# A change to a kernel

A Trainium2 kernel in raw Bass. Each change is traced through the code before it is run; then its result is given, and at the end why.

## The inputs

From the reference program:

~~~python
kernel_name = 'mk_recurrent_d2_jaxref_r8_93f330'
~~~

The reference program's inputs, by name, type and shape:

~~~text
L0_attn_x: float32 [32, 256, 128]
L0_attn_ln1_g: float32 [2, 128]
L0_attn_ln1_b: float32 [2, 128]
L0_attn_ln2_g: float32 [2, 128]
L0_attn_ln2_b: float32 [2, 128]
L0_attn_wq: float32 [2, 128, 128]
L0_attn_bq: float32 [2, 128]
L0_attn_wk: float32 [2, 128, 128]
L0_attn_bk: float32 [2, 128]
L0_attn_wv: float32 [2, 128, 128]
L0_attn_bv: float32 [2, 128]
L0_attn_wo: float32 [2, 128, 128]
L0_attn_w1: float32 [2, 128, 512]
L0_attn_b1: float32 [2, 512]
L0_attn_w2: float32 [2, 512, 128]
L0_ffn_router_w: float32 [64, 128]
L0_ffn_w_gate: float32 [64, 128, 96]
L0_ffn_w_up: float32 [64, 128, 96]
L0_ffn_w_down: float32 [64, 96, 128]
L0_ffn_ws_gate_up: float32 [128, 192]
L0_ffn_ws_down: float32 [96, 128]
L1_attn_Wq: float32 [128, 128]
L1_attn_bq: float32 [128]
L1_attn_Wk: float32 [2, 128, 128]
L1_attn_bk: float32 [2, 128]
L1_attn_Wv: float32 [2, 128, 128]
L1_attn_bv: float32 [2, 128]
L1_attn_Wo: float32 [128, 128]
L1_attn_bo: float32 [128]
L1_attn_ln_g: float32 [128]
L1_attn_ln_b: float32 [128]
L1_ffn_gate_w: float32 [128, 32]
L1_ffn_shared_gate_w: float32 [128, 256]
L1_ffn_shared_up_w: float32 [128, 256]
L1_ffn_shared_down_w: float32 [256, 128]
L1_ffn_routed_gate_w: float32 [32, 128, 256]
L1_ffn_routed_up_w: float32 [32, 128, 256]
L1_ffn_routed_down_w: float32 [32, 256, 128]
~~~

## The kernel

This version passes the check below. Parts that the changes do not touch are left out, as marked.

~~~python
from contextlib import ExitStack
import concourse.bass as bass
from concourse import mybir
F32 = mybir.dt.float32
BF16 = mybir.dt.bfloat16
I32 = mybir.dt.int32
U32 = mybir.dt.uint32
ALU = mybir.AluOpType
ACT = mybir.ActivationFunctionType
X_AXIS = mybir.AxisListType.X
P = 128
C = 128
B = 32
S = 256
# ... lines 15 to 28 left out
EPT = E0 // HALF
# ... lines 30 to 42 left out
def mixed_layers(nc, x, w0, cols, rows, rot, cst, ws, wsd, we0, wd0, w1, we1, out):
# ... lines 44 to 50 left out
    with ctx:
# ... lines 52 to 58 left out
        X = sb("X", [P, NT, C])
# ... lines 60 to 62 left out
        W0 = sb("W0", [P, DEPTH, 1536])
# ... lines 64 to 180 left out
        carrier = sb("carrier", [P, EPT + 1])
# ... lines 182 to 190 left out
        def layers():
# ... lines 192 to 205 left out
            with nc.Block() as block:
# ... lines 207 to 276 left out
                def _(pool):
# ... lines 278 to 335 left out
                    def carry_wait(n):
                        pool.tensor_tensor(carrier[:, n:n + 1], carrier[:, EPT:EPT + 1], carrier[:, EPT:EPT + 1], ALU.add)
# ... lines 338 to 388 left out
                    pool.memset(carrier[:, :], 0.0)
# ... lines 390 to 1196 left out
        def stage3(block):
# ... lines 1198 to 1213 left out
            end = [late([P, E1]) for _ in range(2)]
# ... lines 1215 to 1224 left out
            carrier = sb("carrier1", [P, 4])
# ... lines 1226 to 1254 left out
            class Step:
                def __init__(self, i, m, r):
# ... lines 1257 to 1260 left out
                    self.begin = not known or 0 <= i < HALF
                    self.cont = not known or 1 <= i <= HALF
                    self.end = not known or i >= 2
                    self.ahead = {0: r, -1: r - 1 + m, -2: r - 1, 2: r + 1, 4: r + 2}
                    self.known = known
                def placed_ahead(self, lag):
                    return not self.known or self.ahead[lag] > 0
            def steps(engine, step):
                for i in range(-2, 4):
                    step(Step(i, i % 2, i // 2))
                for i in range(4, HALF + 2):
                    step(Step(i, i % 2, i // 2))
            @block.sync
            def _(sp):
                def load(j, m):
                    sp.dma_start(xi[m], x_t[:, pair_tiles(j), :]).then_inc(ld[m], 16)
                    sp.dma_start(gv[m], ffn0_t[:, pair_tiles(j), :]).then_inc(ld[m], 16)
                def rows(k):
                    m = k.m
                    if k.placed_ahead(0):
                        for g in range(2):
                            sp.wait_ge(placed[m][g], 16 * TPU * k.ahead[0])
                    sp.dma_start(rb[m][:, :, :, R_X1:R_S1].rearrange("p g t c -> p (g t) c"),
                                 X[:, pair_tiles(k.i), :]).then_inc(row_in[m], 16)
                def step(k):
                    i = k.i
                    if k.rows:
                        sp.wait_ge(s["x1"], i + 3)
                        if not k.known or i + 4 < HALF:
                            load(i + 4, k.m)
                    if k.begin:
                        sp.dma_start(big[:, bass.ds(n_w * i, n_w)], we1[:, bass.ds(n_w * i, n_w)])\
                          .then_inc(we1_in, 16)
                        rows(k)
                for j in range(2):
                    load(j, j)
                steps(sp, step)
                sp.wait_ge(we1_in, 16 * HALF)
                for m in range(2):
                    sp.wait_ge(row_in[m], 8 * HALF)
                    for g in range(2):
                        sp.wait_ge(placed[m][g], 8 * TPU * HALF)
            @block.gpsimd
            def _(pool):
                pool.memset(carrier[:, :], 0.0)
                for m in range(2):
                    pool.memset(rb[m][:, :, :, R_KEY:R_X1], 0.0)
                pool.drain()
                def power(a, b, c, d, mean_var, part, n, done):
                    pool.tensor_tensor(a, mean_var[:, :, 1], EPS4[:, 0:a.shape[1]], ALU.add)
                    pool.tensor_scalar(b, mean_var[:, :, 0], -1.0, None, ALU.mult).then_inc(part, 1)
                    pool.wait_ge(part, 2 * n + 1)
                    pool.tensor_tensor(c, a, MHALF4[:, 0:a.shape[1]], ALU.pow).then_inc(part, 1)
                    pool.wait_ge(part, 2 * n + 2)
                    pool.tensor_tensor(d, b, c, ALU.mult).then_inc(done, 1)
                def rstd(p, g):
                    pool.wait_ge(s["stats"], 2 * p + g + 1)
                    power(ve[:, g, :], nm[:, g, :], rs[:, g, :], nr[:, g, :], mv[:, g, :, :], s["pw"], 2 * p + g, s["rstd"])
                def rstd_rows(j):
                    pool.wait_ge(s["statsA"], j + 1)
                    if not isinstance(j, int) or j:
                        pool.wait_ge(s["zA"], j)
                    power(veA, nmA, rsA, nrA, mvA, s["pwA"], j, s["rstdA"])
                def residual(j, m):
                    pool.wait_ge(s["gsil"], j + 1)
                    pool.wait_ge(s["top"], j - 1)
                    pool.tensor_tensor(gv[m], gv[m], X[:, pair_tiles(j), :], ALU.mult).then_inc(s["xm"], 1)
                    pool.wait_ge(s["xm"], j + 1)
                    pool.tensor_tensor(carrier[:, 0:1], carrier[:, 2:3], carrier[:, 3:4], ALU.add)
                    pool.tensor_tensor(X[:, pair_tiles(j), :], gv[m], xi[m], ALU.add).then_inc(s["x1"], 1)
                def key(k):
                    m = 1 - k.m
                    if k.placed_ahead(-1):
                        for g in range(2):
                            pool.wait_ge(placed[m][g], 16 * TPU * k.ahead[-1])
                    pool.tensor_copy(rb[m][:, :, :, R_KEY].rearrange("p g t -> p (g t)"),
                                     CST[:, bass.ds(C_TOKV + PT * (k.i - 1), PT)])
                def place(k, g):
                    p, m, r = k.i - 2, k.m, k.ahead[-2]
                    pool.wait_ge(s["idx"], p + 1)
                    pool.wait_ge(row_in[m], 16 * (r + 1))
# ... lines 1342 to 1348 stand in the diff
                                                    ap=ix[m][:, TPU * g + t:TPU * g + t + 1], axis=0),
                                                in_=rb[m][:, g, t, :], in_offset=None,
                                                bounds_check=SORTED_TILES * P - 1).then_inc(placed[m][g], 16)
                def step(k):
                    if k.end:
                        place(k, 0)
                    if k.rows and k.begin:
                        residual(k.i + 2, k.m)
                    if k.cont:
                        key(k)
                    if k.end:
                        place(k, 1)
                    if k.cont:
                        rstd(k.i - 1, 0)
                    if k.cont:
                        rstd(k.i - 1, 1)
                    if k.rows:
                        rstd_rows(k.i + 2)
                steps(pool, step)
            @block.tensor
            def _(pe):
                def project(i, m, g, b):
                    if isinstance(i, int) and i == 0:
                        pe.wait_ge(s["biases"], 1)
                    pe.wait_ge(s["xT"], 2 * i + g + 1)
                    for t in range(TPU):
                        xt = xT[m][:, g, t * P:(t + 1) * P]
                        pe.matmul(pb[2 * g + t], xt, W1[:, 0:4 * C], start=True, stop=False)
                        pe.matmul(pb[2 * g + t][:, 0:3 * C], ONES[:, :], b_parts[:, :], start=False, stop=True)
                        last = pe.matmul(pb[b][:, t * C:(t + 1) * C], xt, W1[:, 4 * C:5 * C], start=True, stop=True)
                    last.then_inc(s["proj"], 1)
                def hidden(p, m, g):
                    pe.wait_ge(s["qkb"], 2 * p + g + 1)
                    for n in range(2 * TPU):
                        last = pe.matmul(pb[2 * g + n // 2][:, n % 2 * S:(n % 2 + 1) * S],
                                         W1[:, W_SG + n * P:W_SG + (n + 1) * P], xT[m][:, g, :], start=True, stop=True)
                    last.then_inc(s["gu"], 1)
                def states(p, g):
                    pe.wait_ge(s["kn"], 2 * p + g + 1)
                    pe.wait_ge(s["z2"], 2 + 2 * (p - 1) + g + 1)
                    for k in range(2):
                        for t in range(TPU):
                            last = pe.matmul(pb[4 + g][:, k * C:(k + 1) * C], qkp[g][:, t, (k + 1) * C:(k + 2) * C],
                                             vv[g][:, t, k * C:(k + 1) * C], start=(t == 0), stop=(t == TPU - 1))
                    last.then_inc(s["states"], 1)
                def queries(p, g, b):
                    for t in range(TPU):
                        last = pe.transpose(pb[b][:, t * P:(t + 1) * P], qkp[g][:, t, 0:C], ident)
                    last.then_inc(s["qTp"], 1)
                def rows(j, m, g, b):
                    pe.wait_ge(s["zA"], j + 1)
                    for t in range(TPU):
                        last = pe.transpose(pb[b][:, S + t * P:S + (t + 1) * P], zA[m][:, TPU * g + t, :], ident)
                    last.then_inc(s["xTp"], 1)
                def logits(j, m):
                    pe.wait_ge(s["xT"], 2 * j + 2)
                    for g in range(2):
                        for t in range(TPU):
                            last = pe.matmul(logit_bank[:, TPU * g + t, :], xT[m][:, g, t * P:(t + 1) * P],
                                             W1[:, W_GATE:W_GATE + E1], start=True, stop=True)
                    last.then_inc(s["logits"], 1)
                def ranks(i, m):
                    pe.wait_ge(s["oh"], i + 1)
                    for t in range(PT):
                        pe.matmul(rank_bank[:, t, :], TRI[:, :], oh[:, m, t, :], start=True, stop=(t == 0))
                        for n in range(t):
                            pe.matmul(rank_bank[:, t, :], ONES[:, :], oh[:, m, n, :], start=False, stop=(n == t - 1))
                    for t in range(PT):
                        pe.matmul(count_bank, ONES[:, :], oh[:, m, t, :], start=(t == 0), stop=(t == PT - 1))
                def attention(p, g):
                    pe.wait_ge(s["qT"], 2 * p + g + 1)
                    pe.wait_ge(s["state"], 2 * p + g + 1)
                    for t in range(TPU):
                        last = pe.matmul(pb[4 + g][:, S + t * C:S + (t + 1) * C], qT[:, g, t * P:(t + 1) * P],
                                         stt_[g], start=True, stop=True)
                    last.then_inc(s["lin"], 1)
                def shared(p, g, b):
                    pe.wait_ge(s["hmul"], 2 * p + g + 1)
                    for t in range(TPU):
                        for n in range(2):
# ... lines 1429 to 1439 left out
                def step(k):
                    i, m, p = k.i, k.m, k.i - 1
                    if k.cont:
                        if k.end:
                            pe.wait_ge(s["sh"], 2 * p)
                        shared(p, 0, 6)
                    if k.end:
                        pe.wait_ge(s["s1"], 2 * p + 1)
                        turn(p - 1, 1, 7)
                    if k.begin:
                        if k.cont:
                            pe.wait_ge(s["sh"], 2 * p + 1)
                        project(i, m, 0, 6)
                    if k.end:
                        pe.wait_ge(s["zT"], 2 * p)
                        out(p - 1, 1, 7)
                    if k.cont:
                        states(p, 0)
                        pe.wait_ge(s["s1"], 2 * p + 2)
                    if k.begin:
                        pe.wait_ge(s["lg"], i + 1)
                    if k.cont:
# ... lines 1462 to 1464 left out
                    if k.cont:
# ... lines 1466 to 1469 left out
                    if k.cont:
# ... lines 1471 to 1473 left out
                    if k.cont:
                        attention(p, 0)
                    if k.begin:
                        if k.cont:
# ... lines 1478 to 1482 left out
                    if k.cont:
                        attention(p, 1)
                    if k.begin:
# ... lines 1486 to 1488 left out
                    if k.cont:
                        turn(p, 0, 7)
                        if k.begin:
                            pe.wait_ge(s["v1"], 2 * i + 2)
                        else:
                            pe.wait_ge(s["sh"], 2 * p + 1)
                        shared(p, 1, 6)
                    if k.begin:
                        hidden(i, m, 1)
                    if k.cont:
                        pe.wait_ge(s["zT"], 2 * p + 1)
                    if k.turn:
                        logits(i + 1, 1 - m)
                    if k.cont:
                        out(p, 0, 7)
                    if k.end and not k.cont:
                        pe.wait_ge(s["tef"], 1)
                        pe.matmul(pb[0][0:1, 0:P], tef[:, :], ident, start=True, stop=True).then_inc(s["table"], 1)
                steps(pe, step)
            @block.scalar
            def _(act):
                def rooted(i, g):
                    act.wait_ge(s["vb"], 2 * i + g + 1)
                    act.activation(qkp[g][:, :, :], ps[:, 2 * g:2 * g + 2, 0:3 * C], ACT.Silu).then_inc(s["qkb"], 1)
                def squared(g):
                    act.drain()
                    act.activation(sqb[g], qkp[g][:, :, :].rearrange("p t c -> p (t c)"), ACT.Square,
                                   bias=PHALF[:, 0:1]).then_inc(s["sq"], 1)
                def roots(i):
                    act.wait_ge(s["n2"], 2 * i + 2)
                    act.activation(n2[:, :, :], n2[:, :, :], ACT.Sqrt).then_inc(s["nrm"], 1)
                def gate(p, g):
                    act.wait_ge(s["gu"], 2 * p + g + 1)
                    act.activation(hid[g], pb[2 * g], ACT.Silu).then_inc(s["sgate"], 1)
                def queries(k, g, b):
                    if k.turn:
                        act.wait_ge(s["xTp"], 2 * (k.i + 1) + g + 1)
                    act.wait_ge(s["qTp"], 2 * (k.i - 1) + g + 1)
                    act.activation(qT[:, g, :], pb[b][:, half], ACT.Copy).then_inc(s["qT"], 1)
                def turned(j, m, g, b):
                    act.wait_ge(s["xTp"], 2 * j + g + 1)
                    act.activation(xT[m][:, g, :], pb[b][:, other], ACT.Copy).then_inc(s["xT"], 1)
                def row_room(k, lag, m, g):
                    if k.placed_ahead(lag):
                        act.wait_ge(placed[m][g], 16 * TPU * k.ahead[lag])
                def shared(k, g, b):
                    m = 1 - k.m
                    row_room(k, -1, m, g)
                    act.wait_ge(s["down"], 2 * (k.i - 1) + g + 1)
                    act.activation(rb[m][:, g, :, R_SH:ROWW], by_tile(pb[b][:, half]), ACT.Copy).then_inc(s["sh"], 1)
                def norm(p, g):
                    act.wait_ge(s["rstd"], 2 * p + g + 1)
                    for t in range(TPU):
                        last = act.activation(z2[:, g, t, :], pb[4 + g][:, S + t * C:S + (t + 1) * C], ACT.Identity,
                                              bias=nr[:, g, t:t + 1], scale=rs[:, g, t:t + 1])
                    last.then_inc(s["z2"], 1)
                def affine(p, g, b):
                    act.wait_ge(s["zTp"], 2 * p + g + 1)
                    act.activation(zT[:, g, :], pb[b][:, half], ACT.Identity, bias=lb, scale=ls).then_inc(s["zT"], 1)
                def gate_rows(k, lag):
                    m = k.m
                    act.wait_ge(ld[m], 32 * (k.ahead[lag] + 1))
                    act.activation(gv[m], gv[m], ACT.Silu).then_inc(s["gsil"], 1)
                def norm_rows(j, m):
                    act.wait_ge(s["rstdA"], j + 1)
                    for t in range(PT):
                        last = act.activation(zA[m][:, t, :], x1_flat[:, bass.ds(C * (PT * j + t), C)], ACT.Identity,
                                              bias=nrA[:, t:t + 1], scale=rsA[:, t:t + 1])
                    last.then_inc(s["zA"], 1)
                def score(i):
                    act.wait_ge(s["top"], i + 1)
                    act.activation(th, m8[:, :, 0], ACT.Tanh, scale=0.5)
                def weight():
                    act.activation(sc, th, ACT.Identity, bias=PHALF[:, 0:1], scale=0.5)
                def scaled(k):
                    m = 1 - k.m
                    for g in range(2):
                        row_room(k, -1, m, g)
                    for t in range(PT):
                        last = act.activation(rb[m][:, t // TPU, t % TPU, 0:C], zA[m][:, t, :], ACT.Identity,
                                              scale=sc[:, t:t + 1])
# ... lines 1570 to 1576 stand in the diff
                    if k.end:
                        affine(p - 1, 1, 7)
                    if k.cont:
                        gate(p, 1)
                    if k.rows:
                        gate_rows(k, 2)
                    if k.cont:
                        scaled(k)
                    act.drain()
                    if k.turn:
                        norm_rows(i + 1, 1 - m)
                    if k.cont:
                        queries(k, 0, 7)
                    if k.turn:
                        turned(i + 1, 1 - m, 0, 7)
                    if k.begin:
                        score(i)
                        rooted(i, 0)
                        squared(0)
                        weight()
                    if k.cont:
                        queries(k, 1, 7)
                    if k.turn:
                        turned(i + 1, 1 - m, 1, 7)
                    if k.cont:
                        norm(p, 0)
                    if k.begin:
                        rooted(i, 1)
# ... lines 1605 to 1610 stand in the diff
                        roots(i)
                act.activation(carrier_a[:, 1:2], PHALF[:, 0:1], ACT.Copy).then_inc(s["z2"], 2)
                steps(act, step)
            @block.vector
            def _(dve):
                ones = CST[:, C_ONE:C_ONE + E1]
                def of_all(row):
                    return row.unsqueeze(1).to_broadcast([P, PT, E1])
                def values(i, g, b):
                    dve.tensor_tensor(vv[g][:, :, C:2 * C], by_tile(pb[b][:, half]), b_v1, ALU.add).then_inc(s["v1"], 1)
                def bias(i, g):
                    dve.tensor_tensor(vv[g][:, :, 0:C], ps[:, 2 * g:2 * g + 2, 3 * C:4 * C], b_v0, ALU.add)\
                       .then_inc(s["vb"], 1)
                def squares(i, g):
                    dve.wait_ge(s["sq"], 2 * i + g + 1)
                    dve.tensor_reduce(n2[:, g, :], sqb[g].rearrange("p (h d) -> p h d", d=LD), X_AXIS, ALU.add)\
                       .then_inc(s["n2"], 1)
                def inverse(g):
                    dve.reciprocal(rn[:, g, :], n2[:, g, :])
                def normed(g):
                    f = qkp[g][:, :, :].rearrange("p t (h d) -> p (t h) d", d=LD)
                    dve.scalar_tensor_tensor(f, f, 0.5, rn[:, g, :].unsqueeze(2).to_broadcast([P, NG, LD]),
                                             ALU.add, ALU.mult).then_inc(s["kn"], 1)
                def gated(p, g):
                    dve.wait_ge(s["sgate"], 2 * p + g + 1)
                    dve.tensor_tensor(hid[g], pb[2 * g + 1], hid[g], ALU.mult).then_inc(s["hmul"], 1)
                def state_keys(p, g):
                    dve.wait_ge(s["states"], 2 * p + g + 1)
                    dve.tensor_tensor(st0[g], pb[4 + g][:, 0:C], CST[:, C_BLK:C_BLK + C], ALU.mult)
                def state(p, g):
                    dve.tensor_tensor(stt_[g], pb[4 + g][:, C:2 * C], st0[g], ALU.mult).then_inc(s["state"], 1)
                def stats(p, g):
                    dve.wait_ge(s["lin"], 2 * p + g + 1)
                    for t in range(TPU):
                        dve.bn_stats(st[:, g, t, :], pb[4 + g][:, S + t * C:S + (t + 1) * C])
                def moments(p, g):
                    for t in range(TPU):
                        last = dve.bn_aggr(mv[:, g, t, :], st[:, g, t, :])
                    last.then_inc(s["stats"], 1)
                def result(k, g, b):
                    m, p = k.m, k.i - 2
                    if k.placed_ahead(-2):
                        dve.wait_ge(placed[m][g], 16 * TPU * k.ahead[-2])
                    dve.wait_ge(s["wo"], 2 * p + g + 1)
                    dve.tensor_tensor(rb[m][:, g, :, R_S1:R_SH], by_tile(pb[b][:, half]), b_o, ALU.add)\
                       .then_inc(s["s1"], 1)
                def residual(j, m):
                    dve.wait_ge(s["gsil"], j + 1)
                    dve.tensor_tensor(gv[m], gv[m], X[:, pair_tiles(j), :], ALU.mult).then_inc(s["xm"], 1)
                    dve.drain()
                    dve.tensor_tensor(X[:, pair_tiles(j), :], gv[m], xi[m], ALU.add).then_inc(s["x1"], 1)
                    dve.drain()
                def stats_rows(j):
                    dve.wait_ge(s["x1"], j + 1)
                    if not isinstance(j, int) or j:
                        dve.wait_ge(s["rstdA"], j)
                    for t in range(PT):
                        dve.bn_stats(stA[:, t, :], x1_flat[:, bass.ds(C * (PT * j + t), C)])
                def moments_rows(j):
                    for t in range(PT):
                        last = dve.bn_aggr(mvA[:, t, :], stA[:, t, :])
                    last.then_inc(s["statsA"], 1)
                def scores(k):
                    i = k.i
                    if k.end:
                        dve.wait_ge(s["wo"], 2 * (i - 2) + 1)
                    dve.wait_ge(s["logits"], i + 1)
                    dve.tensor_copy(lr[k.m], logit_bank).then_inc(s["lg"], 1)
                def best(i, m):
                    for t in range(PT):
                        last = dve.max(out=m8[:, t, :], in_=lr[m][:, t, :])
                    last.then_inc(s["top"], 1)
                def which(m):
                    for t in range(PT):
                        dve.max_index(out=i8[:, t, :], in_max=m8[:, t, :], in_values=lr[m][:, t, :])
                def number():
                    dve.tensor_copy(eid, i8[:, :, 0])
                def hot(m):
                    dve.tensor_tensor(oh[:, m, :, :], eid.unsqueeze(2).to_broadcast([P, PT, E1]),
                                      of_all(CST[:, C_IOTA:C_IOTA + E1]), ALU.is_equal).then_inc(s["oh"], 1)
                def ranked(m):
                    dve.tensor_tensor(lr[m], rank_bank, of_all(base[:, :]), ALU.add)
                    dve.tensor_tensor(ca[m], count_bank, ca[1 - m], ALU.add)
                def pages_up(m):
                    dve.tensor_scalar(ci[m][:, :], ca[m], float(P - 1), None, ALU.add)
                def pages_of(m):
                    dve.tensor_scalar(ci[m][:, :], ci[m][:, :], P.bit_length() - 1, None, ALU.logical_shift_right)
                def needed(m):
                    dve.tensor_tensor(need[:, :], ci[m][:, :], ci[1 - m][:, :], ALU.subtract)
                    dve.tensor_tensor(end_of[:, :], ci[1 - m][:, :], pages[:, :], ALU.add)
                def given(m):
                    dve.tensor_tensor_scan(end[m], need[:, :], ones, end[1 - m][:, E1 - 1:E1], ALU.add, ALU.mult)
                    dve.tensor_tensor(new[:, :], ci[m][:, :], pages[:, :], ALU.add)
                    dve.scalar_tensor_tensor(far[:, :, :], of_all(end_of[:, :]), float(P), lr[m], ALU.mult, ALU.is_le)
                def fresh(p, m):
                    dve.tensor_tensor(new[:, :], end[m], new[:, :], ALU.subtract)
                    dve.scalar_tensor_tensor(dg[:, :], end[m], CST[:, C_P:C_P + 1], ones,
                                             ALU.is_le, ALU.mult, accum_out=cnt[:, bass.ds(p, 1)])
                def moved():
                    dve.scalar_tensor_tensor(dg[:, :], need[:, :], 0.0, new[:, :], ALU.is_gt, ALU.mult)
                def pushed():
                    dve.scalar_tensor_tensor(far[:, :, :], of_all(dg[:, :]), float(P), far[:, :, :], ALU.mult, ALU.mult)
                    dve.tensor_tensor(pages[:, :], pages[:, :], dg[:, :], ALU.add)
                def added(m):
                    dve.tensor_tensor(lr[m], lr[m], far[:, :, :], ALU.add)
                    dve.scalar_tensor_tensor(base[:, :], pages[:, :], float(P), ca[m], ALU.mult, ALU.add)
                def picked(m):
                    dve.tensor_tensor(far[:, :, :], lr[m], oh[:, m, :, :], ALU.mult)
                def summed():
                    dve.tensor_reduce(sl, far[:, :, :], X_AXIS, ALU.add)
                def slots(k):
                    m = k.m
                    if k.placed_ahead(-2):
                        for g in range(2):
                            dve.wait_ge(placed[m][g], 16 * TPU * k.ahead[-2])
                    dve.tensor_copy(ix[m][:, :], sl).then_inc(s["idx"], 1)
                def table_rows():
                    n_c = SORTED_TILES // IN_FLIGHT
                    dve.memset(TE[:, 0:1, 0:IN_FLIGHT], 0)
                    dve.memset(TE[:, n_c:n_c + 1, IN_FLIGHT:2 * IN_FLIGHT], 0)
                    dve.wait_ge(s["table"], 1)
                    by_chunk = pb[0][0:1, 0:SORTED_TILES].rearrange("p (j k) -> p j k", k=IN_FLIGHT)
                    dve.tensor_copy(TE[:, 0:n_c, IN_FLIGHT:2 * IN_FLIGHT], by_chunk)
                    dve.tensor_copy(TE[:, 1:n_c + 1, 0:IN_FLIGHT], by_chunk)
                    dve.drain()
                    dve.tensor_scalar(TE[:, :, :], TE[:, :, :], E1 - 1, None, ALU.bitwise_and)\
                       .then_inc(table_ready, 1)
                def step(k):
                    i, m, p = k.i, k.m, k.i - 1
                    q = 1 - m
                    if k.cont:
                        dve.wait_ge(s["nrm"], p + 1)
                        dve.tensor_scalar(n2[:, :, :], n2[:, :, :], 1e-6, None, ALU.add)
# ... lines 1744 to 1749 stand in the diff
                    if k.cont:
# ... lines 1751 to 1757 stand in the diff
                        normed(0)
                        needed(q)
                        normed(1)
                    dve.drain()
                    if k.cont:
                        given(q)
                    if k.begin:
                        best(i, m)
                    dve.drain()
                    if k.end:
                        result(k, 1, 7)
                    if k.cont:
                        gated(p, 1)
                        state_keys(p, 0)
                        fresh(p, q)
                    dve.drain()
                    if k.cont:
                        state(p, 0)
                    if k.begin:
                        which(m)
                    dve.drain()
                    if k.begin:
                        number()
                        dve.wait_ge(s["proj"], 2 * i + 1)
                        bias(i, 0)
                        values(i, 0, 6)
                    if k.cont:
                        moved()
                        state_keys(p, 1)
                    dve.drain()
                    if k.begin:
                        hot(m)
                    if k.cont:
                        state(p, 1)
                        pushed()
                        stats(p, 0)
                        dve.drain()
                        moments(p, 0)
                        added(q)
                    if k.begin:
                        squares(i, 0)
                    dve.drain()
                    if k.begin:
                        dve.wait_ge(s["proj"], 2 * i + 2)
                        bias(i, 1)
                        ranked(m)
                        values(i, 1, 6)
                    if k.cont:
                        stats(p, 1)
                        dve.drain()
                        moments(p, 1)
                        picked(q)
                    if k.rows and not k.begin:
                        residual(i + 2, m)
                    if k.rows:
                        stats_rows(i + 2)
                    if k.begin:
                        squares(i, 1)
                        gated(i, 0)
                    if k.rows or k.cont:
                        dve.drain()
                    if k.cont:
                        summed()
                    if k.rows:
                        moments_rows(i + 2)
                    if k.cont and not k.begin:
                        dve.tensor_reduce(tef[:, :], cnt[:, :], X_AXIS, ALU.add).then_inc(s["tef"], 1)
                    if k.end and not k.cont:
                        table_rows()
                def biases():
                    dve.memset(b_parts[:, :], 0.0)
                    dve.tensor_copy(b_left, b_qk)
                    for n in range(3):
                        dve.drain()
                        dve.tensor_copy(b_part, b_left)
                        dve.drain()
                        last = dve.tensor_copy(b_parts[32 * n:32 * n + 1, :], b_part[32 * n:32 * n + 1, :])
                        if n < 2:
                            dve.tensor_tensor(b_left, b_left, b_part, ALU.subtract)
                    last.then_inc(s["biases"], 1)
                for b in (ca[1], end[1], base[:, :], pages[:, :], ci[1][:, :]):
# ... lines 1839 to 2119 left out
~~~

## The check

Each version is built for the chip and then run in the instruction-level simulator with its race detector on. The run must end, and the outputs must be finite and agree with the reference within bounds. A version can fail by a data race, a semaphore race, a deadlock, NaN or inf, wrong values, a read of memory that it has not written, or a refusal by the build. The simulator fills memory that was never written with NaN and refuses most reads of bytes that still belong to an earlier tile. The race detector takes semaphore waits and drains, with what follows from them, as order. Queue order serves between TensorE's matmuls and transposes, except in the row-tile case below; on another engine it does not order a compute instruction's write after an earlier compute instruction's read, whatever the distance. It also counts as data races, when nothing orders them, two engines on one PSUM bank and 32-partition quadrant, reads included; two matmuls from different row tiles of one tiling mode into one bank and quadrant; and two Pool instructions in which different Q7 cores both read or both write the same 16 partitions, the cores being counted from each operand's start partition. A wait on an engine's compute instruction covers its earlier compute instructions. Most reads of SBUF or PSUM bytes last written under another tensor's name are refused, padding included.

## Change 1, to the kernel above

~~~diff
--- before.py
+++ after.py
@@ -1342,7 +1342,6 @@
                     pool.wait_ge(s["xs"], p + 1)
                     pool.wait_ge(s["sh"], 2 * p + g + 1)
                     pool.wait_ge(s["s1"], 2 + 2 * p + g + 1)
-                    pool.tensor_tensor(carrier[:, g:g + 1], carrier[:, 2:3], carrier[:, 3:4], ALU.add)
                     for t in range(TPU):
                         pool.indirect_dma_start(out=srt[:, :],
                                                 out_offset=bass.IndirectOffsetOnAxis(
@@ -1570,7 +1569,7 @@
                     last.then_inc(s["xs"], 1)
                 def step(k):
                     i, m, p = k.i, k.m, k.i - 1
-                    if k.end:
+                    if k.end and k.cont:
                         norm(p - 1, 1)
                     if k.cont:
                         shared(k, 0, 6)
@@ -1605,6 +1604,8 @@
                         squared(1)
                     if k.cont:
                         affine(p, 0, 7)
+                        if not k.begin:
+                            norm(p, 1)
                         shared(k, 1, 6)
                     if k.begin:
                         gate(i, 0)
@@ -1744,6 +1745,9 @@
                         pages_up(q)
                     if k.begin:
                         scores(k)
+                    if k.end and not k.cont:
+                        dve.drain()
+                        slots(k)
                     if k.end:
                         result(k, 0, 7)
                     dve.drain()
@@ -1751,7 +1755,7 @@
                         inverse(0)
                         inverse(1)
                         pages_of(q)
-                    if k.end:
+                    if k.end and k.cont:
                         slots(k)
                     dve.drain()
                     if k.cont:
~~~

### Trace

1. The hunks in order.
 - Hunk 1 (`place`): removes a Pool add into `carrier[:, g:g + 1]` that stood between the waits and the indirect DMAs. It touches `carrier`; the DMAs read `ix[m]` and `rb[m]` and increment `placed[m][g]`.
 - Hunk 2 (scalar `step`): `norm(p - 1, 1)` now needs `k.end and k.cont`.
 - Hunk 3 (scalar `step`): adds `norm(p, 1)` after `affine(p, 0, 7)` when `k.cont` and not `k.begin`. It touches `z2[:, 1]`, bank 5, `rs`, `nr`, and semaphores `rstd` and `z2`.
 - Hunk 4 (vector `step`): adds a drain and `slots(k)` before `result(k, 0, 7)` when `k.end and not k.cont`. It touches `sl`, `ix`, `idx` and `placed`.
 - Hunk 5: the old `slots` is limited to `k.end and k.cont`.

2. Trip counts. `begin` is 0..HALF-1, `cont` is 1..HALF, and `end` is 2..HALF+1. The line that sets `known` is left out; the `range` loops pass plain integers. The first `norm` runs for i=2..HALF, which covers pairs 0..HALF-2. The new one has cont without begin, so i=HALF only, with p=HALF-1. Each pair therefore gets group 1 once. `slots` runs early at i=HALF+1 and at the old place for 2..HALF, again once per pair.

3. Hunk 1: does any byte that the DMA reads lose its order? Columns 0:C are covered by the `xs` wait, R_X1 by `row_in[m] >= 16*(r+1)`, R_S1 by `s1`, R_SH by `sh`, and `ix` by `idx`. R_KEY is written by Pool's own `tensor_copy` in `key`, with no increment. `key` in step i fills `rb[1-m]` for pair i-1, and `place` reads it in step i+1. In between, step i runs `rstd(i-1, 0)`, where `tensor_scalar(...).then_inc(part, 1)` is followed by `pool.wait_ge(part, 2 * n + 1)`. That wait is on a Pool instruction issued after the key copy, so it covers the copy. The add itself was never waited on and ordered none of these bytes.

4. Does `place(k, 1)`, right after `key(k)`, read what `key` writes? `key` uses `m = 1 - k.m` and `place` uses `k.m`, so the buffers differ. The initial memset of R_KEY:R_X1 is followed by `pool.drain()`. Nothing printed reads `carrier[:, 0:2]`.

5. Hunk 3: can `norm(HALF-1, 1)` hang where it now stands? It waits `rstd >= 2p+2`, which Pool gives in step HALF after `place(k, 0)`, `key` and `place(k, 1)`. Those need `sh` of pair HALF-2 (previous step) and `s1` of pair HALF-2, group 1. The latter comes from `result(k, 1, 7)`, which follows `out(p-1, 1, 7)`, which needs `affine(p-1, 1, 7)`, earlier on the scalar queue. `rstd` also needs `stats(p, 1)`, hence `lin` from `attention(p, 1)`. That waits on `qT` (`queries(k, 1, 7)`, earlier on the scalar queue) and on `state`. On the tensor queue `attention(p, 1)` precedes `turn(p, 0, 7)`, whose result `affine(p, 0, 7)` has already consumed. Nothing in the printed chain needs the later `shared(k, 1, 6)`; tensor lines 1462 to 1488 are partly left out.

6. Does the earlier write of `z2[:, 1]` overrun a reader? The old contents are read by `turn(p-1, 1, 7)`, early in tensor step HALF and before `attention(p, 1)`. The chain `lin`, `stats`, `rstd` covers it, so the read is over.

7. Bank 5: the norm reads `pb[5][:, S:]`. Vector reads of that bank (`state_keys`, `state`, `stats`) all precede the `moments(p, 1)` increment. After `attention(p, 1)` the tensor engine's remaining `step` code uses banks 7 and 6, then bank 0. The PSUM page of the Trainium skill makes concurrent access to one bank and quadrant an error even for reads; here the semaphore chain separates them.

8. Semaphore `z2` is incremented by the scalar engine in the same sequence as before (p,0 then p,1), so its values keep their meaning. At i=HALF+1 `affine(p-1, 1, 7)` still waits `zTp`, which `turn` produces after `z2`.

9. Hunk 4: `sl` comes from `summed()` late in step HALF. At HALF+1 the added `dve.drain()` stands before `slots`, so the copy sees finished data, and the `tef` reduction is drained too. `ix[m]` was last read by the DMAs of step HALF-1; `slots` waits `16 * TPU * k.ahead[-2]` on both groups. Those DMAs do not depend on `result` of this step, so no cycle forms. `result` writes `rb` and not `ix`, so swapping the two is harmless.

10. Weighing. No fault was found on the printed lines. The riskiest new access is the scalar write of `z2[:, 1]` with its read of bank 5 in step HALF, closed by `act.wait_ge(s["rstd"], 2 * p + g + 1)`. Next is the key copy ahead of the scatter, closed by `pool.wait_ge(part, 2 * n + 1)`. What remains uncertain is the left-out tensor lines. The forecast is a pass.

Verdict before the run: it passes the check (chance of passing: 87 in 100).

### Result

The version passed the check.

## Why change 1 passed

A near version failed with a data race:

~~~text
RaceCondition: Single-core race (core 0)
READ(W0) without proper synchronization with prior op WRITE(W0) which is DVE instruction #2878, but this READ is only synchronized with DVE instructions through #2877.
Prior Instruction I-15239 : DVE TensorReduce out=[dt.float32@W0_set+2600:[[3072, 128], [1, 4]]] in=[dt.float32@W0_set+2897:[[3072, 128], [32, 4], [1, 32]]] op=AluOpType.add axis=AxisListType.X 
Current Instruction I-15243 : DVE TensorCopy wait:S[mx_placed11]>=224 out=[dt.int32@ix1_set:[[4, 128], [1, 4]]] in=[dt.float32@W0_set+2600:[[3072, 128], [1, 4]]]  update:S[mx_idx]++1
~~~

From that version to this one:

~~~diff
--- before.py
+++ after.py
@@ -1747,4 +1747,5 @@
                         scores(k)
                     if k.end and not k.cont:
+                        dve.drain()
                         slots(k)
                     if k.end:
~~~

The weakest place is the early `slots(k)` in the vector `step` of the trip with `k.end and not k.cont`. It copies `sl`, which `summed()` wrote near the end of the previous trip. On that earlier trip only the reduction into `tef` follows `summed()`, because `k.rows` is false, and it is not followed by a drain. In the new trip every block ahead of the early `slots` is guarded by `k.cont` or `k.begin`, so none runs. The added `dve.drain()` is then the only thing that orders the copy after the reduction.

The near version lacks exactly that line. Its message pairs I-15239, a TensorReduce writing four floats at `W0_set+2600`, with I-15243, a TensorCopy reading the same four into `ix1_set`. The copy is synchronized with DVE instructions only through #2877, and the write is #2878. Its wait on `mx_placed11` concerns the scatters out of `ix` and says nothing about `sl`.

The rule comes from the check: waits and drains are order, and vector queue order alone did not serve here. The VectorE page of the Trainium skill also says that the flush after each operation does not make a same-engine read-after-write safe. On the other trips `slots` stays at its old place behind a drain.

The trace in hindsight. The forecast was right. Step 9 decided it: it named `summed()` as the writer of `sl` and the added `dve.drain()` as what stands before the copy, and the near version's message names that pair. The last step ranked the `z2[:, 1]` write as riskiest instead, which the near run does not bear on. The message's 224 fits `16 * TPU * k.ahead[-2]` with a factor of 7 if `TPU` is 2, whose definition is not printed. Steps 5 to 7 rested partly on left-out tensor lines (`turn`, `out`, the rest of `shared`); the pass settles for the simulator that no hang or bank conflict arose there. Neither version's behaviour on a chip was run.

To carry over. When a vector read is moved to the head of a trip whose guarded blocks are all skipped, check that an explicit drain or wait still stands between it and the write left at the end of the previous trip.
